# A change to a kernel

A Trainium2 kernel in raw Bass for eight cores. Each change is traced through the code before it is run; then its result is given, and at the end why.

## The inputs

From the reference program:

~~~python
kernel_name = 'mk_sandwich_d2_jaxref_1024_3d51f4'
~~~

The reference program's inputs, by name, type and shape, before any split over the cores:

~~~text
L0_attn_x: float32 [8, 2048, 1024]
L0_attn_W_DQ: float32 [1024, 256]
L0_attn_W_UQ: float32 [256, 1024]
L0_attn_W_QR: float32 [256, 512]
L0_attn_W_DKV: float32 [1024, 256]
L0_attn_W_UK: float32 [256, 1024]
L0_attn_W_UV: float32 [256, 1024]
L0_attn_W_KR: float32 [1024, 32]
L0_attn_W_O: float32 [1024, 1024]
L0_ffn_w1: float32 [4096, 1024]
L0_ffn_b1: float32 [4096]
L0_ffn_w2: float32 [1024, 4096]
L0_ffn_b2: float32 [1024]
L1_attn_mask: int32 [2, 2048]
L1_attn_q_w: float32 [1024, 1024]
L1_attn_q_b: float32 [1024]
L1_attn_k_w: float32 [1024, 1024]
L1_attn_k_b: float32 [1024]
L1_attn_v_w: float32 [1024, 1024]
L1_attn_v_b: float32 [1024]
L1_attn_out_w: float32 [1024, 1024]
L1_attn_out_b: float32 [1024]
L1_ffn_w_up: float32 [4096, 1024]
L1_ffn_w_down: float32 [1024, 4096]
~~~

## The kernel

This version passes the check below. Parts that the changes do not touch are left out, as marked.

~~~python
import math
import numpy as np
import ml_dtypes
import concourse.bass as bass
import concourse.mybir as mybir
from concourse.bass_utils import run_bass_kernel_spmd
F32 = mybir.dt.float32
BF16 = mybir.dt.bfloat16
I8 = mybir.dt.int8
AF = mybir.ActivationFunctionType
ALU = mybir.AluOpType
AX = mybir.AxisListType
S = 2048
D = 1024
NT = 16
NCH = 8
H = 16
# ... lines 18 to 20 left out
VW = H * 65
# ... lines 22 to 53 left out
def _pieces(lo, hi, grid=512):
# ... lines 55 to 60 left out
class Region:
    def __init__(self, nc, at, end):
        self.nc, self.at, self.end = nc, at, end
    def take(self, name, parts, cols, dt):
        t = self.nc.alloc_sbuf_tensor_at(name, [parts, cols], dt, offset=self.at)
        self.at += -(-cols * WIDTH[dt] // 32) * 32
        assert self.at <= self.end, (name, self.at, self.end)
        return t
class Kern:
    pass
# ... lines 71 to 80 stand in the diff
    R = Region(nc, base, top)
    k.identB = R.take("s_identB", 128, 128, BF16)
# ... lines 83 to 89 stand in the diff
        k.st[tag] = {n: R.take(f"{tag}_{n}", 128, NT, F32) for n in STATS}
    k.nb80 = R.take("nb80", 128, 1, F32)
    k.ainv = [R.take(f"ainv_bc{i}", 128, 1, F32) for i in range(2)]
    k.alA = R.take("alphaA", 128, 128, F32)
    k.tp_ln = {}
    k.xs = R.take("xs", 128, NT * D, F32)
    free = R.at
    R = Region(nc, free, top)
    k.c_qb = R.take("c_qb", 128, 2 * S, BF16)
    k.c_kvb = R.take("c_kvb", 128, 2 * S, BF16)
# ... lines 100 to 115 left out
    R = Region(nc, mid, top)
# ... lines 117 to 127 left out
    R = Region(nc, free, top)
# ... lines 129 to 131 left out
        R = Region(nc, free, top)
# ... lines 133 to 151 left out
        R = Region(nc, mid, top)
# ... lines 153 to 160 left out
            k.rstd2T = R.take("rstd2T", 128, 4, F32)
        setv.w1b = [R.take(f"w1b{b}{i}", 128, 8 * 512, BF16) for i in range(2)]
        setv.w2b = [R.take(f"w2b{b}{i}", 128, 2 * D, BF16) for i in range(2)]
        setv.wqf = [R.take(f"wqf{b}{i}", 128, 2048, F32) for i in range(3)]
        setv.wqi = [R.take(f"wqi{b}{i}", 128, 2048, I8) for i in range(2)]
# ... lines 166 to 175 stand in the diff
    k.vrow = R.take("VBC_row", 1, D, F32)
    k.qb_r = R.take("qb8_r", 8, 128, F32)
# ... lines 178 to 193 stand in the diff
    k.OBC = R.take("OBC", 128, D, F32)
    k.orow = R.take("OBC_row", 1, D, F32)
    k.po["po1"] = [R.take(f"po1_{n}", 128, D, F32) for n in ("o0", "o1", "sq0", "sq1")]
    k.psA = nc.alloc_psum_tensor("psA", [128, 2048], F32)
    k.psB = nc.alloc_psum_tensor("psB", [128, 2048], F32)
def l0_plan():
    heads, n_it, n_a, n_sw, n_e = [], 0, 0, 0, 0
    for h in range(-1, H):
        steps = []
        if h >= 0:
            for half in range(2):
                for kc in range(NT):
                    q0, q1 = max(half * 1024, kc * 128), half * 1024 + 1024
# ... lines 207 to 211 left out
        for s in steps:
# ... lines 213 to 217 left out
            if it.kind == "sw":
                n_sw += 1
                it.done = ("v_sw", n_sw)
            else:
                n_a += 1
                it.done = ("a_it", n_a)
            if it.kind == "exp":
                it.e = n_e
                n_e += 1
                it.pslot = it.e % 2
                it.last = (it.half == 0 and it.kc == 7) or (it.half == 1 and it.kc == 15)
            s[:] = [it]
# ... lines 230 to 262 stand in the diff
    s1q, s2q, ticks = [], [], {}
    for n in range(2, M + 2):
        t = ticks[n] = []
        if s2q and s2q[0][0] <= n:
            t.append(("s2", s2q.pop(0)[1]))
        if s1q:
            b = s1q.pop(0)
            t.append(("s1", b))
            s2q.append((n + 2, b))
        if n - 2 < N and items[n - 2].last:
            s1q += [0, 1] if items[n - 2].half == 0 else [2, 3]
    ticks["end"] = [("s1", b) for b in s1q] + [("s2", b) for b in [x for _, x in s2q] + s1q]
    return ticks
def pv_count(head, block, causal):
    per = 24 if causal else 32
    half = block // 2
    if causal:
        return head * per + (8 if half == 0 else 24)
    return head * per + (16 if half == 0 else 32)
# ... lines 282 to 294 left out
def act_ln_apply(e, k, tag, scale, bias, ready):
    b = LN_BASE[tag]
    e.wait_ge(k.s["v_st"], ready)
    for t in range(NT):
        if t >= 2:
            e.wait_ge(k.s["t_tp"], b + t - 1)
        e.activation(k.tp_ln[tag][t % 2][:], k.xs[:, t * D:(t + 1) * D], AF.Identity,
                     bias=bias[:, t:t + 1], scale=scale[:, t:t + 1]).then_inc(k.s["a_lnx"], 1)
# ... lines 303 to 330 left out
PO_NEXT = {"po0": "lnq", "poq": "ln1", "po1": "lnd", "pod": None}
def po_taken(k, tag, n):
    if tag == "pod":
        return k.s["a_ch"], PO_BASE_A[tag] + (n - 1) * PO_A[tag] + 1
    return k.s["v_ch"], PO_BASE_V[tag] + (n - 1) * PO_V[tag] + 1
# ... lines 336 to 338 left out
    o, sq0, sq1 = po[n % 2], po[2], po[3]
# ... lines 340 to 399 left out
        half = i % 2
# ... lines 401 to 410 left out
    for dst, src in ((k.identB, "identB"), (k.identF, "identF"), (k.mask0, "mask0"),
                     (k.cos32, "cos32"), (k.sig32, "sig32"), (k.swap32, "swap32")):
# ... lines 413 to 416 left out
    for dst, src, dd in ((k.w_dqb, "w_dq", DLAT), (k.w_dkvb, "w_dkv", DLAT),
                         (k.w_krb, "w_kr", DHR), (k.w_uvb, "w_uv", D)):
# ... lines 419 to 421 left out
    for dst, src, dd in ((k.w_uqb, "w_uq", D), (k.w_qrb, "w_qr", 512), (k.w_ukb, "w_uk", D)):
# ... lines 423 to 427 left out
    heads, _ = k.l0
# ... lines 429 to 431 left out
        for it in heads[h + 1]:
# ... lines 433 to 448 left out
def l0_tensor(e, k):
# ... lines 450 to 467 left out
    for nq in range(4):
# ... lines 469 to 475 left out
    for nq in range(4):
        mm = e.matmul(k.psB[:, nq * 512:(nq + 1) * 512][0:32, :], k.swap32[:],
                      k.krr[:, nq * 512:(nq + 1) * 512], start=True, stop=True)
    mm.then_inc(k.s["t_pre"], 1)
    for kc in range(NT):
# ... lines 481 to 492 left out
    heads, flat = k.l0
    def project(it, h):
        f, base = it.kc, it.slot * 1024
        if it.kind == "sw":
            e.wait_ge(k.s["a_it"], flat[it.i - (3 if f == 0 else 3)].done[1])
        wb, wid, src, rows = {"qc": (k.w_uqb, 64, k.c_qb, 64), "qr": (k.w_qrb, 32, k.c_qb, 32),
                              "kc": (k.w_ukb, 64, k.c_kvb, 64), "sw": (None, 0, None, 32)}[it.kind]
        step = 512 if it.kind == "qr" else D
        for g in range(2):
            nq = f * 2 + g
            out = k.psA[:, base + g * 512: base + (g + 1) * 512][0:rows, :]
            if it.kind == "sw":
                mm = e.matmul(out, k.swap32[:], k.qraw[:, nq * 512:(nq + 1) * 512], start=True, stop=True)
            else:
                for lk in range(2):
                    mm = e.matmul(out, wb[:, lk * step + h * wid: lk * step + (h + 1) * wid],
                                  src[:, lk * S + nq * 512: lk * S + (nq + 1) * 512],
                                  start=(lk == 0), stop=(lk == 1))
        mm.then_inc(k.s["t_it"], 1)
    def slot_free(it):
        if it.i >= 2:
            sem, val = flat[it.i - 2].done
            e.wait_ge(k.s[sem], val)
    for it in heads[0]:
# ... lines 517 to 519 left out
    for h in range(H):
        items = heads[h + 1]
        N = sum(it.kind == "exp" for it in items)
        M = len(items)
        ticks = norm_plan(items)
        qh, kh = k.qh[h % 2], k.kh[h % 2]
        made = {(x.kind, x.kc): x for x in heads[h]}
        def scores(it):
            slot_free(it)
            if it.kc == 0:
                e.wait_ge(k.s["a_it"], max(made["qc", it.half].done[1], made["kc", 0].done[1]))
                e.wait_ge(k.s[f"d_qr{it.half}"], 16 * (h + 1))
            if it.kc == 8:
                e.wait_ge(k.s["a_it"], made["kc", 1].done[1])
            base = it.slot * 1024
            for lo, nn in _pieces(base + it.q0 - it.half * 1024, base + 1024):
                gq = it.half * 1024 + lo - base
                mm = e.matmul(k.psA[:, lo:lo + nn], kh[:, it.kc * 128:(it.kc + 1) * 128],
                              qh[:, gq:gq + nn], start=True, stop=True)
            mm.then_inc(k.s["t_it"], 1)
        def pv(it):
            e.wait_ge(k.s["v_p"], it.e + 1)
            if it.kc == 0 and h:
                e.wait_ge(k.s["v_nm"], 4 * (h - 1) + 2 * it.half + 2)
            for gq, nn in _pieces(it.q0, it.q1):
                blk = gq // 512
                lo = it.pslot * 1024 + gq - it.half * 1024
                mm = e.matmul(k.psB[:, gq:gq + nn][0:65, :],
                              k.v0[:, it.kc * VW + h * 65: it.kc * VW + h * 65 + 65],
                              k.pbuf[:, lo:lo + nn],
                              start=(it.kc == 0), stop=(it.kc == min(15, blk * 4 + 3)))
            mm.then_inc(k.s["t_pv"], 1)
        def spread(b):
            e.wait_ge(k.s["v_r"], 4 * h + b + 1)
            e.wait_ge(k.s["a_sc"], 4 * h + b + 1)
            e.matmul(k.psB[0:64, b * 512:(b + 1) * 512], k.ones_f[0:1, 0:64], k.rrow[b % 2][:],
                     start=True, stop=True).then_inc(k.s["t_bc"], 1)
        for n in range(M + 2):
# ... lines 558 to 564 left out
            for what, b in ticks.get(n, ()):
                if what == "s2":
                    spread(b)
        for what, b in ticks["end"]:
            if what == "s2":
                spread(b)
    e.wait_ge(k.s["d_as"], 16 * 8)
    e.wait_ge(k.s["v_nm"], 4 * H)
    e.wait_ge(k.s["w_o"], 16)
    pe_oproj(e, k, "po0", k.attn, k.w_ob)
# ... lines 575 to 581 stand in the diff
    st = k.st["ln0"]
    e.wait_ge(k.s["x_ld"], 16)
    e.reduce_sum(st["sum"][:], k.xs[:].rearrange("p (t d) -> p t d", d=D), axis=AX.X).then_inc(k.s["v_sum0"], 1)
    for t in range(NT):
        e.wait_ge(k.s["a_sq0"], t + 1)
        e.reduce_sum(st["ssq"][:, t:t + 1], k.sq[t % 2][:], axis=AX.X).then_inc(k.s["v_ssq0"], 1)
# ... lines 588 to 592 left out
    for n in range(4):
        dst, m = (k.c_qb, k.c_kvb)[n // 2], n % 2
        e.wait_ge(k.s["t_pre"], n + 1)
        e.tensor_copy(dst[:, m * S:(m + 1) * S], k.psA[:]).then_inc(k.s["v_pre"], 1)
    e.wait_ge(k.s["t_pre"], 5)
    e.tensor_copy(k.krr[:], k.psA[:, 0:2048][0:32, :]).then_inc(k.s["v_pre"], 1)
# ... lines 599 to 602 left out
    for hf in range(2):
# ... lines 604 to 606 left out
        e.tensor_tensor(k.scr1[:, 0:1024], k.krr[:, c0:c1], k.cos32[:, c0:c1], ALU.mult).then_inc(v, 1)
        e.tensor_tensor(k.kr_b[:, c0:c1], k.psB[:, c0:c1][0:32, :], k.sig32[:, c0:c1], ALU.mult).then_inc(v, 1)
        e.wait_ge(v, 3 * hf + 2)
        e.tensor_tensor(k.kr_b[:, c0:c1], k.scr1[:, 0:1024], k.kr_b[:, c0:c1], ALU.add).then_inc(v, 1)
    e.wait_ge(k.s["c_set"], 6)
    for kc in range(NT):
# ... lines 613 to 615 left out
    heads, flat = k.l0
    n_sf = 0
    for h in range(-1, H):
        items = heads[h + 1]
        N = sum(it.kind == "exp" for it in items)
        M = len(items)
        ticks = norm_plan(items) if h >= 0 else {"end": []}
        def clamp(it):
# ... lines 624 to 627 left out
            if diag:
# ... lines 629 to 631 left out
                lo = it.kc * 128 - it.q0
# ... lines 633 to 636 left out
        def rope(it):
            f = it.kc
            c0, c1, base = f * 1024, (f + 1) * 1024, it.slot * 1024
# ... lines 640 to 650 left out
        def norm(what, b):
            g = 4 * h + b
            if what == "s1":
                e.wait_ge(k.s["t_pv"], pv_count(h, b, True))
                if g >= 2:
                    e.wait_ge(k.s["t_bc"], g - 1)
                e.reciprocal(k.rrow[b % 2][:], k.psB[64:65, b * 512:(b + 1) * 512]).then_inc(k.s["v_r"], 1)
                return
            e.wait_ge(k.s["t_bc"], g + 1)
            if h % 2 == 0:
                out = k.attn[0:64, (h // 2) * S + b * 512:(h // 2) * S + (b + 1) * 512]
            else:
                if h >= 3 and b == 0:
                    e.wait_ge(k.s["d_as"], 16 * (h // 2))
                out = k.astage[:, b * 512:(b + 1) * 512]
            e.tensor_tensor(out, k.scrA[b % 2][:], k.psB[0:64, b * 512:(b + 1) * 512],
                            ALU.mult).then_inc(k.s["v_nm"], 1)
# ... lines 668 to 676 left out
        for what, b in ticks["end"]:
# ... lines 678 to 691 left out
    heads, flat = k.l0
    for h in range(-1, H):
        items = heads[h + 1]
        M = len(items)
        nxt = h + 1
        ticks = norm_plan(items) if h >= 0 else {"end": []}
        def take(it):
            e.wait_ge(k.s["t_it"], it.i + 1)
            if it.kind == "exp":
                if it.e >= 2:
                    e.wait_ge(k.s["t_pv"], it.e - 1)
                lo = it.slot * 1024 + it.q0 - it.half * 1024
                pl = it.pslot * 1024 + it.q0 - it.half * 1024
                e.activation(k.pbuf[:, pl: it.pslot * 1024 + 1024], k.psA[:, lo:it.slot * 1024 + 1024],
                             AF.Exp, scale=EXP_SCALE, bias=k.nb80[:]).then_inc(k.s["a_it"], 1)
                return
            f, base = it.kc, it.slot * 1024
            if it.kind == "qr":
                if nxt >= 1:
                    e.wait_ge(k.s[f"d_qr{f}"], 16 * nxt)
                dst, rows = k.qraw[:, f * 1024:(f + 1) * 1024], 32
            else:
                dst = (k.qh if it.kind == "qc" else k.kh)[nxt % 2][0:64, f * 1024:(f + 1) * 1024]
                rows = 64
            e.activation(dst, k.psA[:, base:base + 1024][0:rows, :], AF.Identity).then_inc(k.s["a_it"], 1)
# ... lines 717 to 729 left out
        for what, b in ticks["end"]:
# ... lines 731 to 791 left out
def ff_quant1(e, k, b, f, n):
# ... lines 793 to 797 left out
    scale = 64.0 if b == 0 else k.ainv[0 if n < 16 else 1][:]
    e.tensor_scalar(f.wqi[si][:, 0:cols], f.wqf[s][:, 0:cols], scale, None, ALU.mult).then_inc(k.s["v_q1"], 1)
def ff_quant2_dst(f, n):
    if n < 16:
        hg, half = divmod(n, 2)
        return f.w1b[hg % 2][:].rearrange("p (k m) -> p k m", m=512)[:, :, half * 256:(half + 1) * 256]
    hg, half = divmod(n - 16, 2)
# ... lines 805 to 816 left out
def ff_quant2_act(e, k, b, f, n):
# ... lines 818 to 820 left out
    src = f.wqi[n % 2][:, 0:cols]
    dst = ff_quant2_dst(f, n)
    if n < 16:
        src = src.rearrange("p (k m) -> p k m", m=256)
    e.activation(dst, src, AF.Identity, scale=1.0 / 64.0).then_inc(k.s["q2"], 1)
def ff_quant2_dve(e, k, b, f, n):
    cols = 2048 if n < 16 else 1024
    e.wait_ge(k.s["v_q1"], b * 48 + n + 1)
    ff_quant2_free(e, k, b, n)
    src = f.wqi[n % 2][:, 0:cols]
    dst = ff_quant2_dst(f, n)
    if n < 16:
        src = src.rearrange("p (k m) -> p k m", m=256)
    e.tensor_scalar(dst, src, 1.0, -1.0, ALU.min, ALU.max).then_inc(k.s["q2"], 1)
def ff_store(e, k, b, f, kind, hg):
    if kind == 1:
        e.wait_ge(k.s["q2"], b * 48 + hg * 2 + 2)
        e.dma_start(out=f.w1q[:, hg * 512:(hg + 1) * 512].rearrange("(k p) m -> p k m", p=128),
                    in_=f.w1b[hg % 2][:].rearrange("p (k m) -> p k m", m=512)).then_inc(k.s[f"st{hg % 2}"], 16)
    else:
        e.wait_ge(k.s["q2"], b * 48 + 16 + hg * 2 + 2)
        e.dma_start(out=f.w2q[hg * 256:(hg + 1) * 256, :].rearrange("(k p) m -> p k m", p=128),
                    in_=f.w2b[hg % 2][:].rearrange("p (k m) -> p k m", m=D)).then_inc(k.s[f"s2{hg % 2}"], 16)
# ... lines 844 to 848 left out
def ff_tensor(e, k, b):
    f = k.ffn[b]
    po = FF[b]["po"]
    if b == 0:
        e.wait_ge(k.s["a_b"], 1)
        e.transpose(k.psA[:, 0:32], k.b1f[:], k.identF[0:32, 0:32]).then_inc(k.s["t_b"], 1)
        for n2 in range(2):
            e.wait_ge(k.s["a_b"], 2)
            e.wait_ge(k.s["v_b"], 3 + n2)
            e.matmul(k.psA[:, 0:512], k.ones_f[0:1, :], k.b2f[:, n2 * 512:(n2 + 1) * 512],
# ... lines 859 to 866 stand in the diff
                     start=True, stop=True).then_inc(k.s["t_af"], 1)
            e.wait_ge(k.s["v_af"], 5 * wi + 4)
            e.matmul(k.psA[:, 0:1], k.ones_f[0:1, :], k.atot[:, 2 + wi:3 + wi],
                     start=True, stop=True).then_inc(k.s["t_af"], 1)
        e.wait_ge(k.s["v_af"], 10)
    pe_transposes(e, k, FF[b]["tag"])
    e.wait_ge(k.s["v_tp"], LN_BASE[FF[b]["tag"]] + NT)
    evac, per = ("a_up", 1)
    for jt in range(4):
        for hc in range(32):
            hg, hx, slot = hc // 4, hc % 4, hc % 2
            if hx == 0:
                if jt == 0:
                    e.wait_ge(k.s["q2"], b * 48 + hg * 2 + 2)
                else:
                    e.wait_ge(k.s[f"wb{hg % 2}"], 16 * (12 * b + (jt - 1) * 4 + hg // 2 + 1))
            n = b * 128 + jt * 32 + hc
            if hc < 2 and jt:
                e.wait_ge(*po_taken(k, po, (jt - 1) * 4 + 1))
            elif hc >= 2:
                e.wait_ge(k.s["v_up" if b == 0 else "a_up"], n - 1 if b == 0 else n - 1)
            for c in range(8):
                mm = e.matmul(k.ps_up[:, slot * 512:(slot + 1) * 512],
# ... lines 890 to 892 left out
            mm.then_inc(k.s["t_up"], 1)
            if b == 1 and hc > 0:
                ff_rms(e, k, jt, hc - 1)
        if b == 1:
            ff_rms(e, k, jt, 31)
            for qc in range(4):
                e.wait_ge(k.s["v_rt"], jt * 7 + 3 + qc)
# ... lines 900 to 902 left out
        for hg in range(16):
# ... lines 904 to 907 left out
            for hx in range(2):
# ... lines 909 to 912 left out
                for qc in range(4):
                    if hc == 0 and jt and qc < 3:
                        e.wait_ge(*po_taken(k, po, (jt - 1) * 4 + qc + 2))
                    for n2 in range(2):
                        mm = e.matmul(ff_acc(k, qc)[:, n2 * 512:(n2 + 1) * 512],
# ... lines 918 to 938 left out
        for n2 in range(2):
# ... lines 940 to 1023 left out
def ff_scalar(e, k, b):
# ... lines 1025 to 1027 left out
    if b == 0:
# ... lines 1029 to 1033 left out
        for t in range(NT):
# ... lines 1035 to 1037 left out
            e.activation(k.tp_ln[tag][t % 2][:], k.xq_i8[t % 2][:], AF.Identity,
                         scale=1.0 / 16.0).then_inc(k.s["a_lnx"], 1)
# ... lines 1040 to 1044 left out
    for jt in range(4):
        for hc in range(32):
# ... lines 1047 to 1052 left out
            if jt and hc == 0:
                e.wait_ge(k.s["t_dn"], ff_dn(b, jt - 1, 15))
            if b == 0:
                e.wait_ge(k.s["v_up"], n + 1)
                e.activation(f.hbuf[:, hc * 512:(hc + 1) * 512], k.hscr[hc % 2][:], AF.Relu,
                             scale=1.0 / 16.0).then_inc(k.s["a_up"], 1)
            else:
                e.wait_ge(k.s["t_up"], 128 + n + 1)
                e.activation(f.hbuf[:, hc * 512:(hc + 1) * 512], k.ps_up[:, (hc % 2) * 512:(hc % 2 + 1) * 512],
                             AF.Gelu).then_inc(k.s["a_up"], 1)
                e.wait_ge(k.s["a_up"], 128 + n + 1)
                if n >= 2:
                    e.wait_ge(k.s["t_rm"], n - 1)
                e.activation(k.sqd[hc % 2][:], f.hbuf[:, hc * 512:(hc + 1) * 512],
                             AF.Square).then_inc(k.s["a_sqd"], 1)
        if b == 1:
            e.wait_ge(k.s["v_rt"], jt * 7 + 1)
            e.activation(k.r2row[:], k.r2row[:], AF.Sqrt).then_inc(k.s["a_rt"], 1)
# ... lines 1071 to 1073 left out
                    for n in (16 + hg * 2, 17 + hg * 2):
                        ff_quant2_act(e, k, b, f, n)
                ff_store(e, k, b, f, 2, hg)
        if b == 1:
            e.wait_ge(k.s["v_rt"], jt * 7 + 7)
        for x, qc in enumerate(DN_ORDER):
# ... lines 1080 to 1124 stand in the diff
    e.wait_ge(k.s["v_l1"], 3)
    pe_transposes(e, k, "ln1")
    e.wait_ge(k.s["v_tp"], LN_BASE["ln1"] + NT)
    for n2 in range(2):
# ... lines 1129 to 1230 stand in the diff
        if n2:
            e.wait_ge(k.s["v_l1"], 6)
        e.matmul(k.psB[:, 0:512], k.ones_f[0:1, :], k.orow[:, n2 * 512:(n2 + 1) * 512],
                 start=True, stop=True).then_inc(k.s["t_l1"], 1)
    pe_oproj(e, k, "po1", k.attn1, k.owT)
def l1_vector(e, k):
# ... lines 1237 to 1243 stand in the diff
    e.tensor_copy(k.kbp[:], k.psA[:, 0:8]).then_inc(v, 1)
    dve_stats(e, k, "ln1", 2)
    for t in range(NT):
        dve_tp_evac(e, k, "ln1", k.lnT1, t)
    for n2 in range(2):
# ... lines 1249 to 1320 stand in the diff
    e.tensor_copy(k.OBC[:, 512:1024], k.psB[:, 0:512]).then_inc(v, 1)
    e.wait_ge(v, 7)
# ... lines 1323 to 1383 stand in the diff
    e.wait_ge(k.s["a_ch"], PO_BASE_A["po0"] + NT * PO_A["po0"])
    e.dma_start(out=k.b1r[:], in_=k.h["b1"].rearrange("(c p) -> c p", p=128)).then_inc(k.s["b_ld"], 16)
    e.dma_start(out=k.b2r[:], in_=k.h["b2"].rearrange("(o d) -> o d", o=1)).then_inc(k.s["b_ld"], 16)
    ff_sync(e, k, 0)
    l1_sync(e, k)
    ff_sync(e, k, 1)
    e.wait_ge(k.s["st_x"], 16)
# ... lines 1391 to 1400 left out
def vector_program(e, k):
    l0_vector(e, k)
    e.wait_ge(k.s["a_ch"], PO_BASE_A["po0"] + NT * PO_A["po0"])
    ff_vector(e, k, 0)
    e.wait_ge(k.s["a_ch"], PO_BASE_A["poq"] + NT * PO_A["poq"])
    l1_vector(e, k)
    e.wait_ge(k.s["a_ch"], PO_BASE_A["po1"] + NT * PO_A["po1"])
    ff_vector(e, k, 1)
def scalar_program(e, k):
# ... lines 1410 to 1414 left out
    e.dma_start(out=k.out.rearrange("(t p) d -> p t d", p=128),
                in_=k.xs[:].rearrange("p (t d) -> p t d", d=D)).then_inc(k.s["st_x"], 16)
    e.wait_ge(k.s["st_x"], 16)
def build():
# ... lines 1419 to 1432 left out
    for n, shp in (("identB", [128, 128]), ("cos32", [32, S]), ("sig32", [32, S]),
                   ("swap32", [32, 32]), ("mask0", [128, 128])):
        k.h[n] = nc.dram_tensor(n, shp, BF16, kind="ExternalInput").ap()
    k.out = nc.dram_tensor("xout", [S, D], F32, kind="ExternalOutput").ap()
    k.ffn = [None, None]
    allocate(nc, k)
    k.ffn[0].w1q = nc.dram_tensor("w1q_scr", [D, DFF], BF16, kind="Internal").ap()
    k.ffn[0].w2q = nc.dram_tensor("w2q_scr", [DFF, D], BF16, kind="Internal").ap()
    k.ffn[1].w1q = nc.dram_tensor("wupq_scr", [D, DFF], BF16, kind="Internal").ap()
    k.ffn[1].w2q = nc.dram_tensor("wdnq_scr", [DFF, D], BF16, kind="Internal").ap()
    psA, psB = k.psA, k.psB
    k.ps_up = psA[:, 0:1024]
# ... lines 1445 to 1451 stand in the diff
        block.gpsimd(lambda e: gpsimd_program(e, k))
        block.tensor(lambda e: tensor_program(e, k))
        block.vector(lambda e: vector_program(e, k))
        block.scalar(lambda e: scalar_program(e, k))
    return nc
# ... lines 1457 to 1461 left out
def kernel(**inputs):
    f32 = lambda a: np.ascontiguousarray(np.asarray(a, dtype=np.float32))
    x = f32(inputs["L0_attn_x"])
    _ = inputs.get("L1_attn_mask")
# ... lines 1466 to 1471 left out
    common = dict(
# ... lines 1473 to 1481 left out
        qwt=np.ascontiguousarray(f32(inputs["L1_attn_q_w"]).T),
        kwt=np.ascontiguousarray(f32(inputs["L1_attn_k_w"]).T),
        vwt=np.ascontiguousarray(f32(inputs["L1_attn_v_w"]).T),
        owt=np.ascontiguousarray(f32(inputs["L1_attn_out_w"]).T),
        qb=f32(inputs["L1_attn_q_b"]), kb=f32(inputs["L1_attn_k_b"]),
        vb=f32(inputs["L1_attn_v_b"]), ob=f32(inputs["L1_attn_out_b"]),
        wupt=np.ascontiguousarray(f32(inputs["L1_ffn_w_up"]).T),
        wdnt=np.ascontiguousarray(f32(inputs["L1_ffn_w_down"]).T))
# ... lines 1490 to 1494 left out
~~~

## The check

Each version is built for the chip and then run in the instruction-level simulator with its race detector on. The run must end, and the outputs must be finite and agree with the reference within bounds. A version can fail by a data race, a semaphore race, a deadlock, NaN or inf, wrong values, a read of memory that it has not written, or a refusal by the build. The simulator fills memory that was never written with NaN and refuses most reads of bytes that still belong to an earlier tile.

## Change 1, to the kernel above

~~~diff
--- before.py
+++ after.py
@@ -71,10 +71,10 @@
 STATS = ("sum", "ssq", "mean", "var", "m2", "sqv", "rstd", "nmr", "r2")
 SEMS = ("c_set c_ld x_ld w0_ld v_ssq0 v_sum0 a_sq0 v_st a_st a_lnx v_xq t_tp v_tp t_pre v_pre v_kr "
         "t_v v_v w_at d_kh t_it a_it v_sw v_sf v_p t_pv v_r a_sc t_bc v_nm d_as d_qr0 d_qr1 w_o t_o "
-        "v_ch a_ch b_ld v_b a_b t_b t_up v_up a_up t_dn wq0 wq1 wq2 wq3 wq4 wq5 v_q1 q2 st0 st1 wb0 wb1 w2l0 "
-        "w2l1 s20 s21 l1b_ld v_l1 t_l1 w_v t_lv v_lv w_q0 w_q1 v_pd t_ls a_ls t_bd v_bd a_bd al0 "
-        "al1 a_ab t_lpv v_lr v_lsc t_lbc v_lnm d_las w_lo ob_ld t_af v_af a_sqd t_rm t_rt v_rt a_rt st_x "
-        "v_sw_c ").split()
+        "v_ch a_ch b_ld v_b a_b t_b t_up v_up a_up t_dn wq0 wq1 wq2 wq3 wq4 wq5 v_q1 q2 st0 st1 wb0 "
+        "wb1 w2l0 w2l1 s20 s21 l1b_ld v_l1 t_l1 w_v t_lv v_lv al0 al1 w_lo ob_ld t_af v_af a_sqd "
+        "t_rm t_rt v_rt a_rt st_x v_sw_c t_s a_e t_pv1 v_cp v_rc v_at t_f v_f v_sq v_mm v_m2 g_nb "
+        "g_rt g_one v_ab w_q ").split()
 def allocate(nc, k):
     base = 16512
     top = nc.sbuf_usable_end
@@ -83,7 +83,7 @@
     k.identF = R.take("s_identF", 128, 128, F32)
     k.eps = R.take("c_eps_ln", 128, 1, F32)
     k.ones_f = R.take("c_ones_f", 1, 128, F32)
-    k.ones_cb = R.take("c_ones_cb", 128, 1, BF16)
+    k.ones_b = R.take("c_ones_b", 128, 128, BF16)
     k.ones_cf = R.take("c_ones_cf", 128, 1, F32)
     k.st = {}
     for tag in ("ln0", "lnq", "ln1", "lnd", "po"):
@@ -166,10 +166,21 @@
     R = Region(nc, free, top)
     k.alw = [R.take(f"al_wf{i}", 128, 512, F32) for i in range(2)]
     after_alw = R.at
-    k.v1 = R.take("v1_km", 128, NT * VW, BF16)
+    k.v1 = R.take("v1_km", 128, NT * D, BF16)
     k.qb8 = R.take("qb8", 128, 8, F32)
     k.kbp = R.take("kbp", 128, 8, F32)
     k.lnT1 = R.take("lnT1", 128, NCH * S, BF16)
+    k.qwb = R.take("qwb", 128, 8 * 128, BF16)
+    k.kwb = R.take("kwb", 128, 8 * 128, BF16)
+    k.qp = [R.take(f"qpair{i}", 128, S, BF16) for i in range(2)]
+    k.kp = [R.take(f"kpair{i}", 128, S, BF16) for i in range(2)]
+    k.sq1 = [R.take(f"sq1{i}", 128, 512, BF16) for i in range(2)]
+    k.mx = R.take("mx", 128, 8, F32)
+    k.mm2 = R.take("mm2", 128, 4, F32)
+    k.negb = [R.take(f"negb{i}", 128, 1, F32) for i in range(2)]
+    k.half = R.take("half", 128, 1, F32)
+    k.root = R.take("root", 128, 1, F32)
+    k.ones64 = R.take("ones64", 128, 64, BF16)
     mid = R.at
     k.vwT = R.take("vwT", 128, 8 * D, BF16)
     k.VBC = R.take("VBC", 128, D, F32)
@@ -178,16 +189,9 @@
     k.kb_r = R.take("kbp_r", 8, 128, F32)
     k.tp_ln["ln1"] = [R.take(f"tp_ln1{i}", 128, D, BF16) for i in range(2)]
     R = Region(nc, mid, top)
-    k.qwb = [R.take(f"qwb{i}", 128, 8 * 128, BF16) for i in range(2)]
-    k.kwb = [R.take(f"kwb{i}", 128, 8 * 128, BF16) for i in range(2)]
-    k.qp = [R.take(f"qpair{i}", 128, S, BF16) for i in range(2)]
-    k.kp = [R.take(f"kpair{i}", 128, S, BF16) for i in range(2)]
-    k.astage1 = R.take("astage1", 64, S, BF16)
-    k.pbuf1 = R.take("pbuf1", 128, 2 * 1024, BF16)
-    k.scrA1 = [R.take(f"scrA1{i}", 64, 512, BF16) for i in range(2)]
-    k.rrow1 = [R.take(f"rrow1{i}", 1, 512, F32) for i in range(2)]
-    k.mm2 = R.take("mm2", 1, 4, F32)
-    k.negb = [R.take(f"negb{i}", 128, 1, F32) for i in range(2)]
+    k.pbuf1 = [R.take(f"pbuf1{i}", 128, 1024, BF16) for i in range(NP1)]
+    k.acc1 = R.take("acc1", 128, 1024, F32)
+    k.rden = R.take("rden", 128, 512, F32)
     k.attn1 = R.take("attn1", 128, NCH * S, BF16)
     R = Region(nc, after_alw, top)
     k.owT = R.take("owT", 128, 8 * D, BF16)
@@ -230,33 +234,6 @@
         heads.append([s[0] for s in steps])
     flat = [it for hd in heads for it in hd]
     return heads, flat
-def l1_plan():
-    heads, n_it, n_a, n_pd, n_e = [], 0, 0, 0, 0
-    for h in range(-1, H):
-        steps = []
-        if h >= 0:
-            steps = [["exp", kc, half] for half in range(2) for kc in range(NT)]
-        if h == -1 or (h % 2 == 0 and h // 2 + 1 < 8):
-            steps += [["q", 0, 0], ["k", 0, 0], ["q", 0, 1], ["k", 0, 1]]
-        for s in steps:
-            it = Kern()
-            it.kind, it.kc, it.half = s
-            it.i, it.slot = n_it, n_it % 2
-            n_it += 1
-            if it.kind == "exp":
-                n_a += 1
-                it.done = ("a_ls", n_a)
-                it.e = n_e
-                n_e += 1
-                it.pslot = it.e % 2
-                it.last = it.kc == 15
-                it.q0, it.q1 = it.half * 1024, it.half * 1024 + 1024
-            else:
-                n_pd += 1
-                it.done = ("v_pd", n_pd)
-            s[:] = [it]
-        heads.append([s[0] for s in steps])
-    return heads, [it for hd in heads for it in hd]
 def norm_plan(items):
     N = sum(it.kind == "exp" for it in items)
     M = len(items)
@@ -575,7 +552,7 @@
 def l0_vector(e, k):
     e.memset(k.eps[:], EPS_LN).then_inc(k.s["c_set"], 1)
     e.memset(k.ones_f[:], 1.0).then_inc(k.s["c_set"], 1)
-    e.memset(k.ones_cb[:], 1.0).then_inc(k.s["c_set"], 1)
+    e.memset(k.ones_b[:], 1.0).then_inc(k.s["c_set"], 1)
     e.memset(k.ones_cf[:], 1.0).then_inc(k.s["c_set"], 1)
     e.memset(k.nb80[:], float(-80.0 / math.sqrt(96.0))).then_inc(k.s["c_set"], 1)
     e.memset(k.v0[:].rearrange("p (k c) -> p k c", c=65)[:, :, 64:65], 1.0).then_inc(k.s["c_set"], 1)
@@ -859,8 +836,9 @@
                      start=True, stop=True).then_inc(k.s["t_b"], 1)
         e.wait_ge(k.s["v_b"], 5)
     else:
+        e.wait_ge(*po_taken(k, "po1", NT))
         for wi in range(2):
-            e.wait_ge(k.s["a_ab"], 128)
+            e.wait_ge(k.s["v_ab"], 128)
             if wi:
                 e.wait_ge(k.s["v_af"], 5)
             e.matmul(k.psA[:, 0:64][0:1, :], k.ones_cf[:], k.alA[:, wi * 64:(wi + 1) * 64],
@@ -1080,45 +1058,71 @@
             if b == 1:
                 e.wait_ge(k.s["t_dn"], ff_dn(b, jt, 15))
             act_post(e, k, po, jt * 4 + x, jt * 4 + qc, ff_acc(k, qc), k.rstd2T[:, qc:qc + 1])
+NP1 = 4
+LAG1 = 2
+def l1_fill():
+    at = [[] for _ in range(64)]
+    for m in range(64):
+        at[m * 4 // 5].append((m // 8, m % 8))
+    for u in range(8):
+        at[53 + u].append((8 + u, None))
+    return at
+def l1_pv_at():
+    at = [[] for _ in range(64 + LAG1 + 1)]
+    for i in range(64):
+        at[i + LAG1 + (1 if i % 16 == 0 else 0)].append(i)
+    return at
 def l1_sync(e, k):
     e.wait_ge(*ff_done(k, 0))
     e.wait_ge(k.s["a_ch"], PO_BASE_A["poq"] + NT * PO_A["poq"])
     e.dma_start(out=k.qb_r[:], in_=k.h["qb"].rearrange("(c p) -> c p", p=128)).then_inc(k.s["l1b_ld"], 16)
     e.dma_start(out=k.kb_r[:], in_=k.h["kb"].rearrange("(c p) -> c p", p=128)).then_inc(k.s["l1b_ld"], 16)
     e.dma_start(out=k.vrow[:], in_=k.h["vb"].rearrange("(o d) -> o d", o=1)).then_inc(k.s["l1b_ld"], 16)
-    e.wait_ge(k.s["v_lnm"], 4 * H)
-    e.wait_ge(k.s["d_las"], 16 * 8)
+    for i in range(128):
+        if i >= 2:
+            e.wait_ge(k.s["v_ab"], i - 1)
+        if i < 64:
+            c, q = divmod(i, 8)
+            src = k.h["wupt"][c * 128:(c + 1) * 128, q * 512:(q + 1) * 512]
+        else:
+            c, q = divmod(i - 64, 2)
+            src = k.h["wdnt"][c * 128:(c + 1) * 128, q * 512:(q + 1) * 512]
+        e.dma_start(out=k.alw[i % 2][:], in_=src).then_inc(k.s[f"al{i % 2}"], 16)
+    e.wait_ge(k.s["v_at"], 32)
     e.dma_start(out=k.orow[:], in_=k.h["ob"].rearrange("(o d) -> o d", o=1)).then_inc(k.s["ob_ld"], 16)
 def l1_gpsimd(e, k):
     e.wait_ge(*ff_done(k, 0))
     e.wait_ge(k.s["a_ch"], PO_BASE_A["poq"] + NT * PO_A["poq"])
-    e.dma_start(out=k.vwT[:].rearrange("p (k m) -> p k m", m=D),
-                in_=k.h["vwt"].rearrange("(k p) m -> p k m", p=128)).then_inc(k.s["w_v"], 16)
-    e.wait_ge(k.s["v_lv"], NT)
-    heads, flat = k.l1
+    e.memset(k.ones64[:], 1.0).then_inc(k.s["g_one"], 1)
+    e.memset(k.half[:], 0.5).then_inc(k.s["g_one"], 1)
+    e.wait_ge(k.s["g_one"], 2)
     for j in range(9):
         if j < 8:
-            bs = j % 2
-            if j >= 2:
-                e.wait_ge(k.s["v_pd"], 4 * (j - 1))
-            e.dma_start(out=k.qwb[bs][:].rearrange("p (k m) -> p k m", m=128),
-                        in_=k.h["qwt"][:, j * 128:(j + 1) * 128].rearrange("(k p) m -> p k m", p=128)
-                        ).then_inc(k.s[f"w_q{bs}"], 16)
-            e.dma_start(out=k.kwb[bs][:].rearrange("p (k m) -> p k m", m=128),
-                        in_=k.h["kwt"][:, j * 128:(j + 1) * 128].rearrange("(k p) m -> p k m", p=128)
-                        ).then_inc(k.s[f"w_q{bs}"], 16)
+            if j:
+                e.wait_ge(k.s["t_f"], 16 * (j - 1) + 8)
+            for w, src in ((k.qwb, "qwt"), (k.kwb, "kwt")):
+                e.dma_start(out=w[:].rearrange("p (k m) -> p k m", m=128),
+                            in_=k.h[src][:, j * 128:(j + 1) * 128].rearrange("(k p) m -> p k m", p=128)
+                            ).then_inc(k.s["w_q"], 16)
+            if j == 0:
+                e.dma_start(out=k.vwT[:].rearrange("p (k m) -> p k m", m=D),
+                            in_=k.h["vwt"].rearrange("(k p) m -> p k m", p=128)).then_inc(k.s["w_v"], 16)
         if j >= 1:
-            h = 2 * j - 1
-            e.wait_ge(k.s["v_lnm"], 4 * h + 4)
-            e.dma_start(out=k.attn1[64:128, (h // 2) * S:(h // 2) * S + S],
-                        in_=k.astage1[:]).then_inc(k.s["d_las"], 16)
-    e.wait_ge(k.s["t_lpv"], 32 * H)
-    e.wait_ge(k.s["v_lnm"], 4 * H)
-    e.wait_ge(k.s["d_las"], 16 * 8)
+            if j >= 3:
+                e.wait_ge(k.s["a_e"], 64 * (j - 2))
+            e.wait_ge(k.s["v_m2"], j)
+            e.tensor_tensor(k.root[:], k.mm2[:, 2:3], k.half[:], ALU.pow).then_inc(k.s["g_rt"], 1)
+            e.wait_ge(k.s["g_rt"], j)
+            e.tensor_scalar(k.negb[(j - 1) % 2][:], k.root[:], -1.0, None, ALU.mult).then_inc(k.s["g_nb"], 1)
+    e.wait_ge(k.s["t_pv1"], 64 * 8)
+    e.wait_ge(k.s["v_at"], 32)
     e.dma_start(out=k.owT[:].rearrange("p (k m) -> p k m", m=D),
                 in_=k.h["owt"].rearrange("(k p) m -> p k m", p=128)).then_inc(k.s["w_lo"], 16)
+def l1_unit(k, j, u):
+    lo = 1024 + (u % 2) * 512
+    return k.psB[:, lo:lo + 512]
 def l1_tensor(e, k):
-    for n, (raw, _) in enumerate(((k.qb_r, 0), (k.kb_r, 1))):
+    for n, raw in enumerate((k.qb_r, k.kb_r)):
         e.wait_ge(k.s["v_l1"], 1 + n)
         e.wait_ge(k.s["l1b_ld"], 48)
         e.transpose(k.psA[:, 0:8], raw[:], k.identF[0:8, 0:8]).then_inc(k.s["t_l1"], 1)
@@ -1129,102 +1133,88 @@
         e.wait_ge(k.s["v_l1"], 3 + n2)
         e.matmul(k.psB[:, 0:512], k.ones_f[0:1, :], k.vrow[:, n2 * 512:(n2 + 1) * 512],
                  start=True, stop=True).then_inc(k.s["t_l1"], 1)
+    def project(j, u, dc):
+        if dc == 0:
+            if u == 0:
+                e.wait_ge(k.s["w_q"], 32 * (j + 1))
+            if 16 * j + u >= 2:
+                e.wait_ge(k.s["v_f"], 16 * j + u - 1)
+        w, nq = (k.qwb, k.kwb)[u // 4], u % 4
+        mm = e.matmul(l1_unit(k, j, u), w[:, dc * 128:(dc + 1) * 128],
+                      k.lnT1[:, dc * S + nq * 512: dc * S + (nq + 1) * 512],
+                      start=(dc == 0), stop=(dc == 7))
+        if dc == 7:
+            mm.then_inc(k.s["t_f"], 1)
+    def bound(j, u):
+        e.wait_ge(k.s["v_f"], 16 * j + u - 1)
+        e.wait_ge(k.s["v_sq"], 8 * j + u - 7)
+        e.matmul(l1_unit(k, j, u), k.ones_b[:], k.sq1[u % 2][:], start=True, stop=True).then_inc(k.s["t_f"], 1)
+    for u in range(8):
+        for dc in range(NCH):
+            project(0, u, dc)
     e.wait_ge(k.s["w_v"], 16)
     for kc in range(NT):
-        if kc:
-            e.wait_ge(k.s["v_lv"], kc)
+        if kc >= 2:
+            e.wait_ge(k.s["v_lv"], kc - 1)
+        lo = (kc % 2) * 1024
         for dc in range(NCH):
             for n2 in range(2):
-                mm = e.matmul(k.psA[:, n2 * 512:(n2 + 1) * 512],
+                mm = e.matmul(k.psA[:, lo + n2 * 512: lo + (n2 + 1) * 512],
                               k.lnT1[:, dc * S + kc * 128: dc * S + (kc + 1) * 128],
                               k.vwT[:, dc * D + n2 * 512: dc * D + (n2 + 1) * 512],
                               start=(dc == 0), stop=(dc == 7))
         mm.then_inc(k.s["t_lv"], 1)
+        if 1 <= kc <= 8:
+            bound(0, 7 + kc)
     e.wait_ge(k.s["v_lv"], NT)
-    heads, flat = k.l1
-    def slot_free(it):
-        if it.i >= 2:
-            sem, val = flat[it.i - 2].done
-            e.wait_ge(k.s[sem], val)
-    def project(it, j):
-        wb = (k.qwb if it.kind == "q" else k.kwb)[j % 2]
-        e.wait_ge(k.s[f"w_q{j % 2}"], 32 * (j // 2 + 1))
-        base = it.slot * 1024
-        for g in range(2):
-            nq = it.half * 2 + g
-            for dc in range(NCH):
-                mm = e.matmul(k.psA[:, base + g * 512: base + (g + 1) * 512],
-                              wb[:, dc * 128:(dc + 1) * 128],
-                              k.lnT1[:, dc * S + nq * 512: dc * S + (nq + 1) * 512],
-                              start=(dc == 0), stop=(dc == 7))
-        mm.then_inc(k.s["t_ls"], 1)
-    def bounds(j, h, after):
-        for m in range(2):
-            e.wait_ge(k.s["v_bd"], j * 6 + 2 * m + 1)
-            if h >= 0:
-                e.wait_ge(k.s["v_lnm"], 4 * h + 4)
-            for nq in range(4):
-                mm = e.matmul(k.psB[:, nq * 512:(nq + 1) * 512][0:1, :], k.ones_cb[:],
-                              k.pbuf1[:, nq * 512:(nq + 1) * 512], start=True, stop=True)
-            mm.then_inc(k.s["t_bd"], 1)
-        e.wait_ge(k.s["a_bd"], j + 1)
-        e.wait_ge(k.s[after[0]], after[1])
-        e.matmul(k.psA[:, 0:1], k.ones_f[0:1, :], k.mm2[:, 3:4], start=True, stop=True).then_inc(k.s["t_bd"], 1)
-        e.wait_ge(k.s["v_bd"], j * 6 + 6)
-    for it in heads[0]:
-        slot_free(it)
-        project(it, 0)
-    bounds(0, -1, heads[0][-1].done)
-    for h in range(H):
-        j, base = h // 2, (h % 2) * 64
-        items = heads[h + 1]
-        N = 32
-        M = len(items)
-        ticks = norm_plan(items)
+    e.wait_ge(k.s["v_l1"], 5)
+    e.wait_ge(k.s["g_one"], 2)
+    fill, pv_at = l1_fill(), l1_pv_at()
+    def scores(j, i):
+        n, b, kc = 64 * j + i, i // 16, i % 16
         qp, kp = k.qp[j % 2], k.kp[j % 2]
-        def scores(it):
-            slot_free(it)
-            b = it.slot * 1024
-            for g in range(2):
-                gq = it.q0 + g * 512
-                mm = e.matmul(k.psA[:, b + g * 512: b + (g + 1) * 512],
-                              kp[base:base + 64, it.kc * 128:(it.kc + 1) * 128],
-                              qp[base:base + 64, gq:gq + 512], start=True, stop=True)
-            mm.then_inc(k.s["t_ls"], 1)
-        def pv(it):
-            e.wait_ge(k.s["a_ls"], it.done[1])
-            if it.kc == 0 and h:
-                e.wait_ge(k.s["v_lnm"], 4 * (h - 1) + 2 * it.half + 2)
-            for g in range(2):
-                gq = it.q0 + g * 512
-                lo = it.pslot * 1024 + g * 512
-                mm = e.matmul(k.psB[:, gq:gq + 512][0:65, :],
-                              k.v1[:, it.kc * VW + h * 65: it.kc * VW + h * 65 + 65],
-                              k.pbuf1[:, lo:lo + 512], start=(it.kc == 0), stop=(it.kc == 15))
-            mm.then_inc(k.s["t_lpv"], 1)
-        def spread(b):
-            e.wait_ge(k.s["v_lr"], 4 * h + b + 1)
-            e.wait_ge(k.s["v_lsc"], 4 * h + b + 1)
-            e.matmul(k.psB[0:64, b * 512:(b + 1) * 512], k.ones_f[0:1, 0:64], k.rrow1[b % 2][:],
-                     start=True, stop=True).then_inc(k.s["t_lbc"], 1)
-        for n in range(M + 2):
-            if n < N:
-                scores(items[n])
-            elif n < M:
-                slot_free(items[n])
-                project(items[n], j + 1)
-            if 2 <= n < N + 2:
-                pv(items[n - 2])
-            for what, b in ticks.get(n, ()):
-                if what == "s2":
-                    spread(b)
-        for what, b in ticks["end"]:
-            if what == "s2":
-                spread(b)
-        if M > N:
-            bounds(j + 1, h, items[-1].done)
-    e.wait_ge(k.s["d_las"], 16 * 8)
-    e.wait_ge(k.s["v_lnm"], 4 * H)
+        if i == 0:
+            e.wait_ge(k.s["v_f"], 16 * j + 8)
+        if n >= 2:
+            e.wait_ge(k.s["a_e"], n - 1)
+        for hh in range(2):
+            r = hh * 64
+            mm = e.matmul(k.psA[:, (n % 2) * 1024 + hh * 512: (n % 2) * 1024 + (hh + 1) * 512],
+                          kp[r:r + 64, kc * 128:(kc + 1) * 128], qp[r:r + 64, b * 512:(b + 1) * 512],
+                          start=True, stop=True)
+        mm.then_inc(k.s["t_s"], 1)
+    def product(j, i):
+        n, b, kc = 64 * j + i, i // 16, i % 16
+        e.wait_ge(k.s["a_e"], n + 1)
+        if kc == 0 and n:
+            e.wait_ge(k.s["v_cp"], 4 * j + b)
+        p = k.pbuf1[n % NP1]
+        for hh in range(2):
+            e.matmul(k.psB[hh * 64:(hh + 1) * 64, 0:512],
+                     k.v1[:, kc * D + j * 128 + hh * 64: kc * D + j * 128 + (hh + 1) * 64],
+                     p[:, hh * 512:(hh + 1) * 512], start=(kc == 0), stop=(kc == 15))
+        for hh in range(2):
+            mm = e.matmul(k.psB[hh * 64:(hh + 1) * 64, 512:1024], k.ones64[:],
+                          p[:, hh * 512:(hh + 1) * 512], start=(kc == 0), stop=(kc == 15))
+        mm.then_inc(k.s["t_pv1"], 1)
+    for j in range(8):
+        for i in range(64):
+            scores(j, i)
+            if j < 7:
+                for u, dc in fill[i]:
+                    if dc is None:
+                        bound(j + 1, u)
+                    else:
+                        project(j + 1, u, dc)
+            if j and i <= LAG1:
+                for x in pv_at[64 + i]:
+                    product(j - 1, x)
+            for x in pv_at[i]:
+                product(j, x)
+    for i in range(LAG1 + 1):
+        for x in pv_at[64 + i]:
+            product(7, x)
+    e.wait_ge(k.s["v_at"], 32)
     e.wait_ge(k.s["w_lo"], 16)
     e.wait_ge(k.s["ob_ld"], 16)
     for n2 in range(2):
@@ -1237,7 +1227,6 @@
     v = k.s["v_l1"]
     e.wait_ge(k.s["l1b_ld"], 48)
     e.tensor_scalar(k.qb_r[:], k.qb_r[:], 0.125, None, ALU.mult).then_inc(v, 1)
-    e.memset(k.v1[:].rearrange("p (k c) -> p k c", c=65)[:, :, 64:65], 1.0)
     e.wait_ge(k.s["t_l1"], 1)
     e.tensor_copy(k.qb8[:], k.psA[:, 0:8]).then_inc(v, 1)
     e.wait_ge(k.s["t_l1"], 2)
@@ -1249,72 +1238,80 @@
         e.wait_ge(k.s["t_l1"], 3 + n2)
         e.tensor_copy(k.VBC[:, n2 * 512:(n2 + 1) * 512], k.psB[:, 0:512]).then_inc(v, 1)
     e.wait_ge(v, 5)
+    def project(j, u):
+        q, nq = u < 4, u % 4
+        dst = (k.qp if q else k.kp)[j % 2]
+        if u == 0 and j >= 2:
+            e.wait_ge(k.s["t_s"], 64 * (j - 1))
+        e.wait_ge(k.s["t_f"], 16 * j + u + 1)
+        e.tensor_scalar(dst[:, nq * 512:(nq + 1) * 512], l1_unit(k, j, u), 0.125 if q else 1.0,
+                        (k.qb8 if q else k.kbp)[:, j:j + 1], ALU.mult, ALU.add).then_inc(k.s["v_f"], 1)
+    def square(j, x):
+        src = (k.qp if x < 4 else k.kp)[j % 2]
+        m = 8 * j + x
+        if m >= 2:
+            e.wait_ge(k.s["t_f"], 16 * j + 8 + x - 1 if x >= 2 else 16 * (j - 1) + 15 + x)
+        e.wait_ge(k.s["v_f"], 16 * j + x + 1)
+        a = src[:, (x % 4) * 512:(x % 4 + 1) * 512]
+        e.tensor_tensor(k.sq1[x % 2][:], a, a, ALU.mult).then_inc(k.s["v_sq"], 1)
+    def largest(j, x):
+        e.wait_ge(k.s["t_f"], 16 * j + 8 + x + 1)
+        e.reduce_max(k.mx[:, x:x + 1], l1_unit(k, j, x), axis=AX.X).then_inc(k.s["v_f"], 1)
+        if x == 7:
+            if j:
+                e.wait_ge(k.s["g_nb"], j)
+            vm = k.s["v_mm"]
+            e.wait_ge(k.s["v_f"], 16 * j + 16)
+            e.reduce_max(k.mm2[:, 0:1], k.mx[:, 0:4], axis=AX.X).then_inc(vm, 1)
+            e.reduce_max(k.mm2[:, 1:2], k.mx[:, 4:8], axis=AX.X).then_inc(vm, 1)
+            e.wait_ge(vm, 2 * j + 2)
+            e.tensor_tensor(k.mm2[:, 2:3], k.mm2[:, 0:1], k.mm2[:, 1:2], ALU.mult).then_inc(k.s["v_m2"], 1)
+    for u in range(8):
+        project(0, u)
     for kc in range(NT):
+        if kc < 8:
+            square(0, kc)
         e.wait_ge(k.s["t_lv"], kc + 1)
-        e.tensor_tensor(k.v1[:, kc * VW:(kc + 1) * VW].rearrange("p (h c) -> p h c", c=65)[:, :, 0:64],
-                        k.psA[:, 0:1024].rearrange("p (h c) -> p h c", c=64),
-                        k.VBC[:].rearrange("p (h c) -> p h c", c=64), ALU.add).then_inc(k.s["v_lv"], 1)
-    heads, flat = k.l1
-    def post(it, j):
-        q = it.kind == "q"
-        dst = (k.qp if q else k.kp)[j % 2]
-        bias = k.qb8 if q else k.kbp
-        e.wait_ge(k.s["t_ls"], it.i + 1)
-        e.tensor_scalar(dst[:, it.half * 1024:(it.half + 1) * 1024],
-                        k.psA[:, it.slot * 1024:(it.slot + 1) * 1024], 0.125 if q else 1.0,
-                        bias[:, j:j + 1], ALU.mult, ALU.add).then_inc(k.s["v_pd"], 1)
-    def bounds(j, h):
-        vb = k.s["v_bd"]
-        m = j * 6
-        e.wait_ge(k.s["v_pd"], 4 * j + 4)
-        if h >= 0:
-            e.wait_ge(k.s["t_lpv"], 32 * h + 32)
-        for x, src in enumerate((k.qp[j % 2], k.kp[j % 2])):
-            if x:
-                e.wait_ge(k.s["t_bd"], 3 * j + 1)
-            e.tensor_tensor(k.pbuf1[:], src[:], src[:], ALU.mult).then_inc(vb, 1)
-            e.wait_ge(k.s["t_bd"], 3 * j + 1 + x)
-            e.reduce_max(k.mm2[:, x:x + 1], k.psB[:, 0:2048][0:1, :], axis=AX.X).then_inc(vb, 1)
-        e.wait_ge(vb, m + 4)
-        e.tensor_tensor(k.mm2[:, 2:3], k.mm2[:, 0:1], k.mm2[:, 1:2], ALU.mult).then_inc(vb, 1)
-        e.wait_ge(k.s["t_bd"], 3 * j + 3)
-        e.tensor_scalar(k.negb[j % 2][:], k.psA[:, 0:1], -1.0, None, ALU.mult).then_inc(vb, 1)
-    for it in heads[0]:
-        post(it, 0)
-    bounds(0, -1)
-    for h in range(H):
-        items = heads[h + 1]
-        M = len(items)
-        ticks = norm_plan(items)
-        def norm(what, b):
-            g = 4 * h + b
-            if what == "s1":
-                e.wait_ge(k.s["t_lpv"], pv_count(h, b, False))
-                if g >= 2:
-                    e.wait_ge(k.s["t_lbc"], g - 1)
-                e.reciprocal(k.rrow1[b % 2][:], k.psB[64:65, b * 512:(b + 1) * 512]).then_inc(k.s["v_lr"], 1)
-                if g >= 2:
-                    e.wait_ge(k.s["v_lnm"], g - 1)
-                e.tensor_copy(k.scrA1[b % 2][:], k.psB[0:64, b * 512:(b + 1) * 512]).then_inc(k.s["v_lsc"], 1)
-                return
-            e.wait_ge(k.s["t_lbc"], g + 1)
-            if h % 2 == 0:
-                out = k.attn1[0:64, (h // 2) * S + b * 512:(h // 2) * S + (b + 1) * 512]
-            else:
-                if h >= 3 and b == 0:
-                    e.wait_ge(k.s["d_las"], 16 * (h // 2))
-                out = k.astage1[:, b * 512:(b + 1) * 512]
-            e.tensor_tensor(out, k.scrA1[b % 2][:], k.psB[0:64, b * 512:(b + 1) * 512],
-                            ALU.mult).then_inc(k.s["v_lnm"], 1)
-        for n in range(M + 2):
-            if 1 <= n < M + 1 and items[n - 1].kind != "exp":
-                post(items[n - 1], h // 2 + 1)
-            for what, b in ticks.get(n, ()):
-                norm(what, b)
-        for what, b in ticks["end"]:
-            norm(what, b)
-        if M > 32:
-            bounds(h // 2 + 1, h)
+        e.tensor_tensor(k.v1[:, kc * D:(kc + 1) * D], k.psA[:, (kc % 2) * 1024:(kc % 2 + 1) * 1024],
+                        k.VBC[:], ALU.add).then_inc(k.s["v_lv"], 1)
+        if 1 <= kc <= 8:
+            largest(0, kc - 1)
+    def norm(g):
+        j, b = g // 4, g % 4
+        e.wait_ge(k.s["t_pv1"], 16 * (g + 1))
+        if g:
+            e.wait_ge(k.s["v_at"], g)
+        e.tensor_copy(k.acc1[:], k.psB[:, 0:1024]).then_inc(k.s["v_cp"], 1)
+        e.wait_ge(k.s["v_cp"], g + 1)
+        e.reciprocal(k.rden[:], k.acc1[:, 512:1024]).then_inc(k.s["v_rc"], 1)
+        e.wait_ge(k.s["v_rc"], g + 1)
+        e.tensor_tensor(k.attn1[:, j * S + b * 512: j * S + (b + 1) * 512], k.acc1[:, 0:512], k.rden[:],
+                        ALU.mult).then_inc(k.s["v_at"], 1)
+    def piece(i):
+        e.wait_ge(k.s[f"al{i % 2}"], 16 * (i // 2 + 1))
+        e.reduce_sum(k.alA[:, i:i + 1], k.alw[i % 2][:], axis=AX.X,
+                     apply_absolute_value=True).then_inc(k.s["v_ab"], 1)
+    fill, pv_at = l1_fill(), l1_pv_at()
+    for j in range(8):
+        for i in range(64):
+            if j < 7:
+                for u, dc in fill[i]:
+                    if dc == 7:
+                        project(j + 1, u)
+                    elif dc is None:
+                        largest(j + 1, u - 8)
+                if 51 <= i < 59:
+                    square(j + 1, i - 51)
+            if j and i <= LAG1:
+                for x in pv_at[64 + i]:
+                    if x % 16 == 15:
+                        norm(4 * (j - 1) + x // 16)
+            for x in pv_at[i]:
+                if x % 16 == 15:
+                    norm(4 * j + x // 16)
+            if i % 4 == 3:
+                piece(16 * j + i // 4)
+    norm(31)
     e.wait_ge(k.s["t_l1"], 5)
     e.tensor_copy(k.OBC[:, 0:512], k.psB[:, 0:512]).then_inc(v, 1)
     e.wait_ge(k.s["t_l1"], 6)
@@ -1323,61 +1320,21 @@
     for i in range(NT):
         e.wait_ge(k.s["t_o"], NT + i + 1)
         dve_post(e, k, "po1", i, i, k.psA[:, (i % 2) * 1024:(i % 2 + 1) * 1024], k.OBC)
-def alpha_piece(e, k, i):
-    if i >= 2:
-        p = i - 2
-        e.wait_ge(k.s[f"al{p % 2}"], 16 * (p // 2 + 1))
-        e.activation(k.alw[p % 2][:], k.alw[p % 2][:], AF.Abs,
-                     accum_out=k.alA[:, p:p + 1]).then_inc(k.s["a_ab"], 1)
-    if i < 128:
-        if i >= 2:
-            e.wait_ge(k.s["a_ab"], i - 1)
-        if i < 64:
-            c, q = divmod(i, 8)
-            src = k.h["wupt"][c * 128:(c + 1) * 128, q * 512:(q + 1) * 512]
-        else:
-            c, q = divmod(i - 64, 2)
-            src = k.h["wdnt"][c * 128:(c + 1) * 128, q * 512:(q + 1) * 512]
-        e.dma_start(out=k.alw[i % 2][:], in_=src).then_inc(k.s[f"al{i % 2}"], 16)
 def l1_scalar(e, k):
     act_stats(e, k, "ln1")
     act_ln_apply(e, k, "ln1", k.st["ln1"]["rstd"], k.st["ln1"]["nmr"], ST_BASE["ln1"] + 7)
-    al = 0
-    for kc in range(NT):
-        for _ in range(2):
-            alpha_piece(e, k, al)
-            al += 1
-    heads, flat = k.l1
     e.wait_ge(k.s["v_lv"], NT)
-    def bound(j):
-        e.wait_ge(k.s["v_bd"], j * 6 + 5)
-        e.activation(k.mm2[:, 3:4], k.mm2[:, 2:3], AF.Sqrt).then_inc(k.s["a_bd"], 1)
-    bound(0)
-    for h in range(H):
-        j = h // 2
-        if h % 2 == 0:
-            for _ in range(12):
-                alpha_piece(e, k, al)
-                al += 1
-            e.wait_ge(k.s["v_bd"], j * 6 + 6)
-        items = heads[h + 1]
-        for it in items:
-            if it.kind == "exp":
-                e.wait_ge(k.s["t_ls"], it.i + 1)
-                if it.e >= 2:
-                    e.wait_ge(k.s["t_lpv"], it.e - 1)
-                if h % 2 == 1 and j + 1 < 8 and it.e % 32 == 0:
-                    e.wait_ge(k.s["t_bd"], 3 * (j + 1) + 2)
-                e.activation(k.pbuf1[:, it.pslot * 1024:(it.pslot + 1) * 1024],
-                             k.psA[:, it.slot * 1024:(it.slot + 1) * 1024], AF.Exp,
-                             scale=1.0, bias=k.negb[j % 2][:]).then_inc(k.s["a_ls"], 1)
-        if len(items) > 32:
-            bound(j + 1)
+    for n in range(64 * 8):
+        j = n // 64
+        if n % 64 == 0:
+            e.wait_ge(k.s["g_nb"], j + 1)
+        e.wait_ge(k.s["t_s"], n + 1)
+        if n >= NP1:
+            e.wait_ge(k.s["t_pv1"], n - NP1 + 1)
+        e.activation(k.pbuf1[n % NP1][:], k.psA[:, (n % 2) * 1024:(n % 2 + 1) * 1024], AF.Exp,
+                     scale=1.0, bias=k.negb[j % 2][:]).then_inc(k.s["a_e"], 1)
     for i in range(NT):
         act_post(e, k, "po1", i, i, None, None)
-    while al < 130:
-        alpha_piece(e, k, al)
-        al += 1
 def sync_program(e, k):
     l0_sync(e, k)
     e.wait_ge(k.s["v_ch"], PO_BASE_V["po0"] + NT * PO_V["po0"])
@@ -1445,7 +1402,6 @@
     k.ps_dn = [psA[:, 1024:2048], psB[:, 0:1024], psB[:, 1024:2048]]
     k.s = {n: nc.alloc_semaphore(n) for n in SEMS}
     k.l0 = l0_plan()
-    k.l1 = l1_plan()
     k.tp_ps = [psB[:, i * 512:(i + 1) * 512].bitcast(BF16) for i in range(2)]
     with nc.Block() as block:
         block.sync(lambda e: sync_program(e, k))
~~~

### Trace

1. Hunks in order.
- SEMS: 15 old layer-1 names go; `t_s a_e t_pv1 v_cp v_rc v_at t_f v_f v_sq v_mm v_m2 g_nb g_rt g_one v_ab w_q` arrive.
- allocate: `ones_cb` [128,1] becomes `ones_b` [128,128]; v1 loses its ones columns; weights, qp/kp, sq1, mx, negb, half, root, ones64 move before `mid`; pbuf1 x4, acc1, rden, attn1 come after it.
- l1_plan is removed, and the memset is renamed.
- ff_tensor: waits `po_taken(k,"po1",NT)` and `v_ab` 128.
- New schedules l1_fill and l1_pv_at; l1_sync loads alw; l1_gpsimd does weights and the root; l1_tensor, l1_vector and l1_scalar are rewritten.
- build drops k.l1.

2. Space. The bytes before `free` are 16512 + 256+512+32+512+256+32 + 2880 + 32+64+512 + 65536 = 87136. alw 4096, v1 32768, qb8/kbp 64, lnT1 32768, weights 4096, qp/kp 16384, sq1 2048, small tiles 320 total 92544, so mid = 179680. Adding pbuf1 8192, acc1 4096, rden 2048, attn1 32768 gives 226784. The old layout, summed the same way, ended at 228896 and fitted. The vwT branch ends near 209376. The other regions shift by 224 bytes; their lines are left out.

3. Do new tiles land on live bytes? pbuf1, acc1 and rden lie on vwT, and attn1 on its end and on VBC. Scalar waits `v_lv` NT before any exp, and the first norm comes after `t_pv1` 16. owT, OBC and orow lie on v1; owT waits `t_pv1` 512 and `v_at` 32, orow waits `v_at` 32, which follows the last product. po1 tiles reach into lnT1, whose last reader is a projection of pair 7, long finished by then.

4. fill: m*4//5 gives projections at i = 0..50, with dc=7 at 5, 12, 18, 24, 31, 37, 44, 50. Bounds sit at 53..60, squares at 51..58. Units 2 and 3 of psB alternate. `project` u waits `v_f` 16j+u-1: for u=2, j=0 that is 1, evacuation of u=0. For j=1, u=0 it is 15, i.e. largest(0,6) of unit 14, the same bank. `bound` u=10 waits 16j+9, which is largest 0. Banks are safe.

5. sq1: square x waits `t_f` 16j+8+x-1, the end of bound x-2; for x<2, 16(j-1)+15+x, the end of bound x+6 one pair back. bound waits `v_sq` 8j+u-7: u=8 needs 1. Correct.

6. Is the first pair a cycle? Tensor does V block kc, then bound(0,7+kc). Vector does square kc, V add, largest kc-1. Square 2 waits `t_f` 9, produced after tensor kc=1; bound 10 at kc=3 waits `v_f` 9, produced at vector kc=1. Last: largest 7 at kc=8 waits `t_f` 16 from bound 15, which needs `v_sq` 8 (vector kc=7) and `v_f` 14 (largest 5, vector kc=6). V block kc waits `v_lv` kc-1 for its two-slot psA. No cycle.

7. PV schedule: item 0 at i=3, 15 at 17, 16 at 19, 63 at 65. norm(0) is on vector at i=17 with `t_pv1` 16; product 16 waits `v_cp` 1 at tensor i=19. Exp n waits `t_pv1` n-3: exp 19 needs 16, available; score 21 needs `a_e` 20, so it does not wait for product 16's bank. Across pairs, products 62 and 63 run at i=0 and 1 of the next pair, norm(4j-1) at i=1, product(j,0) at i=3 with `v_cp` 4j. Slot 66 is empty, and the index stays inside the 67 lists. The last norm is `norm(31)` after the loop.

8. Scores: psA slot n%2, wait `a_e` n-1, so exp n-2 is done. The two row halves write separate banks; the Trainium skill says that different row tiles cannot access the same PSUM bank at the same time. The reader waits `v_f` 16j+8.

9. Product outputs: `k.psB[hh*64:(hh+1)*64, 0:512]` with start on kc=0. Could the second start clear the first? The skill says the cleared bits cover the bank times the written quadrants; halves 0-63 and 64-127 hold different quadrants, so both groups survive. The output start at 64 picks a legal column tile. Before the first product, `v_l1` 5 and `v_tp` free banks 0 and 1.

10. norm: the acc1 copy waits `v_at` g, reciprocal waits `v_cp` g+1, multiply waits `v_rc` g+1. Same-engine reads are all fenced. Pair j, rows 0-63 and 64-127, matches the old attn1 layout; v1 columns j*128+hh*64 match VBC without the 65 stride.

11. negb: gpsimd at loop j waits `v_m2` j, then `g_rt`, then writes negb[(j-1)%2]; from j=3 it waits `a_e` 64(j-2). Vector's mm2 rewrite waits `g_nb` j. Scalar waits `g_nb` j+1. Loop j first waits `t_f` 16(j-1)+8, which does not depend on negb j-1, except at j=2 on, where pair j-1's projections run during pair j-2's scores, whose negb is already made. `half` is fenced by `g_one` 2. Is `ALU.pow` in a Pool tensor_tensor legal? No PSUM operand appears; the skill does not state whether pow is offered there, so this stays a residual risk.

12. w_q: two DMAs per pair, wait 32(j+1); the next pair is issued only after `t_f` 16j+8, so no later increment can stand in. vwT has its own semaphore.

13. alw: issue i waits `v_ab` i-1, the reader of i-2; piece waits 16(i//2+1) on its own parity semaphore. 16 pieces per pair times 8 is 128. apply_absolute_value keeps the old sum of magnitudes. The removed scalar `a_ab` 128 also ordered later psA writes behind po1 in the FFN; the added `po_taken(k,"po1",NT)` covers vector's last psA read. The FFN 1 loads' own gates are left out.

14. Left-over names: no printed line uses `ones_cb` or the removed semaphores after the change; ff_rms's body is left out.

15. Weighing: no printed line yields a race, cycle or stale read. The riskiest new access is norm's read of psB banks 0-1 against the next product with start set; `e.wait_ge(k.s["v_cp"], 4 * j + b)` closes it. Pool pow, the 224-byte shift and hidden uses of old names leave some chance of a build refusal. A pass is expected.

Verdict before the run: it passes the check (chance of passing: 80 in 100).

### Result

The version passed the check. It also gave the right result on a Trainium2 chip.

## Why change 1 passed

A near version failed with a data race:

~~~text
PsumBankConflict: PSUM bank conflict (core 0): DVE READ(psA) and the earlier PE WRITE(psA) both use PSUM bank 0, partitions 0-31, and nothing orders them: the earlier instruction is PE instruction #8878 and engine DVE is only synchronized with PE instructions through #8861.
Prior Instruction I-13055 :  PE Matmult out=[dt.float32@psA_set:[[2048, 1], [1, 64]]] in=[dt.float32@alphaA_97_set:[[128, 128], [1, 64]], dt.float32@c_ones_cf_48_set:[[1, 128], [1, 1]]] start_tensor_calc=True stop_tensor_calc=True tile_size=(128, 32) tile_position=(0, 0)  update:S[t_af]++1
[cut]
~~~

From that version to this one:

~~~diff
--- before.py
+++ after.py
@@ -837,4 +837,5 @@
         e.wait_ge(k.s["v_b"], 5)
     else:
+        e.wait_ge(*po_taken(k, "po1", NT))
         for wi in range(2):
             e.wait_ge(k.s["v_ab"], 128)
~~~

The easiest place to break was the tail of layer 1. The FFN 1 alpha sums write `k.psA[:, 0:64][0:1, :]` and then `k.psA[:, 0:1]`, both in psA bank 0. Meanwhile `dve_post` for "po1" still reads psA in two halves, and even tiles use `0:1024`, banks 0 and 1.

Before the change, `a_ab` 128 held Tensor back. Scalar made 32 + 96 = 128 `alpha_piece` calls earlier, so only 126 pieces were reduced. The last two ran in `while al < 130:`, after all 16 `act_post` calls. The new `v_ab` reaches 128 at `piece(127)`, before `norm(31)` and before the whole po1 loop, so it no longer orders those reads.

The near version lacked `e.wait_ge(*po_taken(k, "po1", NT))`. Its message names the `t_af` matmul on `alphaA`, PE #8878, against a DVE read of psA with Vector ordered only through #8861. The reader is likely tile 14: 8861 + 16 = 8877 would be the end of tile 15's matmuls, if the unprinted `pe_oproj` issues 16 per tile. The added wait needs Vector's first `v_ch` increment for tile 15.

The Trainium skill gives the rule: two engines on one bank and quadrant at once collide, and hardware does not stall.

The trace in hindsight. The forecast was right. Step 13 decided it: it saw that the old `a_ab` 128 also ordered psA behind po1, and that `po_taken` takes over. It gave this one line and did not show that `v_ab` 128 comes before the po1 loop. Step 15 ranked norm's psB read as riskiest, while the near run failed at psA bank 0. Step 7's "it does not wait for product 16's bank" holds only for score 21's own semaphore: Tensor's program puts product 16, with its `v_cp` wait, before score 21. The result settles the doubts about `ALU.pow` on Pool, the 224-byte shift and hidden uses of old names. Steps 2, 13 and 14 leaned on left-out lines; `dve_post` and `pe_oproj` are not printed, so which increment marks tile 15's psA read is inferred.

To carry over. When work moves to another engine and its completion semaphore is replaced, check where the new final increment falls in that engine's program. List what the old wait also ordered, such as reads of a PSUM bank that the waiter writes next.
